# A change to a kernel

A Trainium2 kernel in raw Bass. Each change is traced through the code before it is run; then its result is given, and at the end why.

## The inputs

From the reference program:

~~~python
kernel_name = 'mk_recurrent_d2_jaxref_r8_72f45d'
~~~

The reference program's inputs, by name, type and shape:

~~~text
L0_attn_hidden_states: float32 [2, 1024, 256]
L0_attn_W_in: float32 [10304, 256]
L0_attn_conv_w: float32 [6144, 4]
L0_attn_conv_b: float32 [6144]
L0_attn_dt_bias: float32 [64]
L0_attn_A_log: float32 [64]
L0_attn_D: float32 [64]
L0_attn_norm_weight: float32 [4096]
L0_attn_W_out: float32 [256, 4096]
L0_ffn_SU_ug: float32 [256]
L0_ffn_SU_dp: float32 [1024]
L0_ffn_Wscale_ug: float32 [2048]
L0_ffn_Wscale_dp: float32 [256]
L0_ffn_W_up: float32 [1024, 256]
L0_ffn_W_gate: float32 [1024, 256]
L0_ffn_W_down: float32 [256, 1024]
L1_attn_Wq: float32 [256, 256]
L1_attn_bq: float32 [256]
L1_attn_Wk: float32 [256, 256]
L1_attn_bk: float32 [256]
L1_attn_Wv: float32 [256, 256]
L1_attn_bv: float32 [256]
L1_attn_Wo: float32 [256, 256]
L1_attn_bo: float32 [256]
L1_ffn_gate_w: float32 [16, 256]
L1_ffn_expert_gate_up: float32 [16, 352, 256]
L1_ffn_expert_down: float32 [16, 256, 176]
L1_ffn_shared_gate_up: float32 [1408, 256]
L1_ffn_shared_down: float32 [256, 704]
L1_ffn_shared_gate_vec: float32 [1, 256]
~~~

## The kernel

This version passes the check below. Parts that the changes do not touch are left out, as marked.

~~~python
import numpy as np
from contextlib import ExitStack
import concourse.bass as bass
from concourse import mybir
ACT = mybir.ActivationFunctionType
ALU = mybir.AluOpType
AX = mybir.AxisListType
F32 = mybir.dt.float32
F32R = mybir.dt.float32r
BF16 = mybir.dt.bfloat16
U32 = mybir.dt.uint32
P = 128
T = 2048
D = 256
# ... lines 15 to 19 left out
GX = GH * HP
INTER = H0 * HP
Q = 128
CPS = 1024 // Q
# ... lines 24 to 36 left out
    def bank(self, name, n=512, dt=F32):
# ... lines 38 to 47 left out
def from_one(eng, *sems, by=1):
    for sem in sems:
        eng.sem_inc(sem, by)
# ... lines 51 to 54 left out
def layernorm(nc, tag, X, x_dram, XH, XL, ident):
    with ExitStack() as ctx:
# ... lines 57 to 64 left out
        with nc.Block() as block:
# ... lines 66 to 76 left out
            def _(dve):
# ... lines 78 to 80 left out
                with dve.Fori(0, NT) as t:
# ... lines 82 to 94 left out
                with dve.Fori(0, NT // 2) as i:
# ... lines 96 to 104 left out
            def _(pe):
                from_one(pe, transposed)
                with pe.Fori(0, NT // 2) as i:
# ... lines 108 to 115 left out
            def _(act):
                with act.Fori(0, NT // 2) as i:
# ... lines 118 to 120 left out
def decay_tables(nc, w_dt, dt_bias, a_log, XH, XL, ident, TE1, TDT, TDTD, DCH, cs3):
    with ExitStack() as ctx:
# ... lines 123 to 135 left out
        with nc.Block() as block:
# ... lines 137 to 157 left out
            def _(pe):
# ... lines 159 to 165 left out
                with pe.Fori(0, NCH) as c:
# ... lines 167 to 172 left out
                for i in range(2):
                    pe.matmul(pd[i][:, :], last127[:, :],
                              TE1[:, :, :, :].rearrange("p g c h -> p (g c h)")[:, i * 512:(i + 1) * 512],
# ... lines 176 to 191 left out
            def _(dve):
# ... lines 193 to 200 left out
                then(dve.tensor_copy(wh[:, :, :], w[:, :, :]))
                then(dve.tensor_tensor(wl[:, :, :], w[:, :, :], wh[:, :, :].bitcast(F32), ALU.subtract))
                dve.wait_ge(a, 5)
                then(dve.tensor_scalar(aneg[:, :], aneg[:, :], -1.0, None, ALU.mult))
                then(dve.tensor_scalar(r[:, :], z[:, :], 0.0, None, ALU.max))
                then(dve.scalar_tensor_tensor(u[:, :], r[:, :], -2.0, z[:, :], ALU.mult, ALU.add))
                dve.wait_ge(a, 6)
                then(dve.tensor_scalar(u[:, :], e[:, :], 1.0, None, ALU.add))
                dve.wait_ge(a, 7)
                then(dve.tensor_scalar(z[:, :], u[:, :], 1.0, None, ALU.is_equal))
                then(dve.tensor_tensor(ln[:, :], ln[:, :], z[:, :], ALU.add))
                then(dve.scalar_tensor_tensor(u[:, :], u[:, :], -1.0, z[:, :], ALU.add, ALU.add))
                then(dve.reciprocal(u[:, :], u[:, :]))
                then(dve.tensor_tensor(e[:, :], e[:, :], ln[:, :], ALU.mult))
                then(dve.tensor_tensor(e[:, :], e[:, :], u[:, :], ALU.mult))
                then(dve.tensor_tensor(z[:, :], e[:, :], r[:, :], ALU.add))
                then(dve.memset(u[:, :], 1.0))
                then(dve.memset(u[:, :].rearrange("p (c q) -> p c q", q=Q)[:, :, 0:1], 0.0))
                then(dve.tensor_scalar(r[:, :], z[:, :], aneg[:, 0:1], None, ALU.mult))
                then(dve.tensor_tensor_scan(ln[:, :], u[:, :], r[:, :], 0.0, ALU.mult, ALU.add))
                cs_c = ln[:, :].rearrange("p (c q) -> p c q", q=Q)
                then(dve.tensor_tensor(r[:, :].rearrange("p (c q) -> p c q", q=Q),
                                       cs_c[:, :, Q - 1:Q].to_broadcast([P, NCH, Q]), cs_c, ALU.subtract))
                dve.wait_ge(a, 9)
                then(dve.tensor_copy(e[H0:P, :], z[H0:P, :]))
                then(dve.tensor_tensor(z[:, :], z[:, :], r[:, :], ALU.mult))
                then(dve.tensor_scalar(r[:, :].bitcast(U32), ln[:, :].bitcast(U32), 0xFFFF0000, None, ALU.bitwise_and))
                then(dve.tensor_tensor(ln[:, :], ln[:, :], r[:, :], ALU.subtract))
                then(dve.tensor_scalar(u[:, :].bitcast(U32), ln[:, :].bitcast(U32), 0xFFFF0000, None, ALU.bitwise_and))
                then(dve.tensor_tensor(ln[:, :], ln[:, :], u[:, :], ALU.subtract))
                with dve.Fori(0, NCH) as c:
                    dve.wait_ge(turned, c + 1)
                    dve.tensor_copy(st1[:, :], e[:, bass.ds(c * Q, Q)])
                    dve.tensor_copy(st2[:, :], z[:, bass.ds(c * Q, Q)]).then_inc(staged, 1)
                    dve.wait_ge(turned, c + 2)
                    for tab, at in ((TE1, 0), (TDT, 1), (TDTD, 2)):
                        last = dve.tensor_copy(tab[:, :, c, :],
                                               pt[:, at * H0:(at + 1) * H0].rearrange("p (g h) -> p g h", g=G0))
                    last.then_inc(kept, 1)
# ... lines 240 to 246 stand in the diff
          mask4, ident, TE1, TDT, TDTD, DCH, ACC):
    NIT = G0 * 2
    with ExitStack() as ctx:
        s = Scope(nc, ctx, "mix")
        w_raw = s.sb("w_raw", [P, KD, GX + 2 * N0 + GX])
        NXBC = GX + 2 * N0
        wx_hi, wx_lo = (s.sb(n, [P, KD, NXBC], F32R) for n in ("wx_hi", "wx_lo"))
        wg_hi, wg_lo = (s.sb(n, [P, 2, KD, GX], F32R) for n in ("wg_hi", "wg_lo"))
        wo_raw, wo = s.sb("wo_raw", [P, GX // P, D]), s.sb("wo", [P, 2, GX // P, D])
        xs = [[s.sb(f"xs{b}{part}", [P, KD, TB], F32R) for part in range(2)] for b in range(2)]
        cw, cb = s.sb("cw", [P, G0, NCT, 4]), s.sb("cb", [P, G0, NCT])
        nw, dsk = s.sb("nw", [P, INTER // P]), s.sb("dsk", [P, H0])
        xp = [s.sb(f"xp{j}", [P, TB + 3]) for j in range(2)]
        halo = s.sb("halo", [P, NCT, 3])
        cv = [s.sb(f"cv{j}", [P, NCT, TB]) for j in range(2)]
        cth = [s.sb(f"cth{j}", [P, TB]) for j in range(2)]
        xtok, xdt, xdtd, xd, sg, t1, y, gt = (
            [s.sb(f"{n}{j}", [P, GX]) for j in range(2)] for n in ("xtok", "xdt", "xdtd", "xd", "sg", "t1", "y", "gt"))
        btok = [s.sb(f"btok{j}", [P, N0]) for j in range(2)]
        lm = [s.sb(f"lm{j}", [P, GH, Q]) for j in range(2)]
        tg, junk, carry, decayed = (s.sb(n, [P, GX]) for n in ("tg", "junk", "carry", "decayed"))
        ss, rs = ([s.sb(f"{n}{j}", [P, 1]) for j in range(2)] for n in ("ss", "rs"))
        half, eps_sum, zero = s.sb("half", [P, 1]), s.sb("eps_sum", [P, 1]), s.sb("zero", [P, 1])
        rl = [s.sb(f"rl{j}", [27, GH, Q], BF16) for j in range(2)]
        ll = [s.sb(f"ll{j}", [27, Q], BF16) for j in range(2)]
        maskb, identb = s.sb("maskb", [P, 4 * Q], BF16), s.sb("identb", [P, P], BF16)
        pp, pxt, pmisc, pyos, pyd, pgt = (s.bank(n) for n in ("pp", "pxt", "pmisc", "pyos", "pyd", "pgt"))
        pd = s.bank("pd", 1024)
        tabs_in, const, made, self_v, made_v, halo_v = (
            s.sem(n) for n in ("tabs_in", "const", "made", "self_v", "made_v", "halo_v"))
        w_in_s, wx_split, wg_split, wo_split, pool_v = (
            s.sem(n) for n in ("w_in", "wx_split", "wg_split", "wo_split", "pool_v"))
        xs_in, cs_in = ([s.sem(f"{n}{j}") for j in range(2)] for n in ("xs_in", "cs_in"))
        (proj_done, xp_filled, pp_free, taps_done, cth_done, conv_done, xt_done, misc_done, d_done, gate_done,
         gt_done, op_done, yo_done, yd_done, s_done, xtok_ready, btok_ready, l_done, tg_done, sq_done, gts_done,
         m_done, sg_done, t1_done, t1x_done, y_done, z_done, carry_done, acc_done, xops_done, cd_done, rs_done) = (
            s.sem(n) for n in (
                "proj_done", "xp_filled", "pp_free", "taps_done", "cth_done", "conv_done", "xt_done", "misc_done",
                "d_done", "gate_done", "gt_done", "op_done", "yo_done", "yd_done", "s_done", "xtok_ready",
                "btok_ready", "l_done", "tg_done", "sq_done", "gts_done", "m_done", "sg_done", "t1_done", "t1x_done",
                "y_done", "z_done", "carry_done", "acc_done", "xops_done", "cd_done", "rs_done"))
        masks_f, rows_f, ones_f = junk, y[0], xp[0]
        hi_v, lo_v = (a.rearrange("(k p) t -> p k t", p=P) for a in (xs_hi, xs_lo))
        def heads(ap, it, j):
            flat = ap[:, :, :, :].rearrange("p g (b s) h -> p (g b) (s h)", b=2)
            return flat[:, it, j * GH:(j + 1) * GH].unsqueeze(2).to_broadcast([P, GH, HP])
        def by_head(ap):
            return ap[:, :].rearrange("p (h c) -> p h c", h=GH)
# ... lines 295 to 305 stand in the diff
                sp.dma_start(cw[:, :, :, :], conv_w).then_inc(tabs_in, 16)
                sp.dma_start(cb[:, :, :], conv_b).then_inc(tabs_in, 16)
                sp.dma_start(nw[:, :], norm_w).then_inc(tabs_in, 16)
                sp.dma_start(dsk[:, :], d_skip.partition_broadcast(P)).then_inc(tabs_in, 16)
                sp.dma_start(masks_f[:, :], mask4).then_inc(const, 16)
                sp.dma_start(rows_f[0:27, :], sel_rows[:, 0:512]).then_inc(const, 16)
                sp.dma_start(y[1][0:27, :], sel_rows[:, 512:1024]).then_inc(const, 16)
                sp.dma_start(ones_f[0:27, 0:Q], one_rows).then_inc(const, 16)
                def load_weights(it):
                    sp.dma_start(w_raw[:, :, :], w_in[it // 2]).then_inc(w_in_s, 16)
                    sp.dma_start(wo_raw[:, :, :], w_out[it // 2]).then_inc(w_in_s, 16)
                def load_xs(it, blk):
                    at = bass.ds((it % 2) * (T // 2) + blk * TB, TB)
                    sp.dma_start(xs[blk][0][:, :, :].bitcast(F32), hi_v[:, :, at]).then_inc(xs_in[blk], 16)
                    sp.dma_start(xs[blk][1][:, :, :].bitcast(F32), lo_v[:, :, at]).then_inc(xs_in[blk], 16)
                def load_cs(it, j):
                    g, at = it // 2, bass.ds((it % 2) * (T // 2) + j * Q, Q)
                    sp.dma_start(rl[j % 2][0:3, :, :], cs3[:, bass.ds(g * GH, GH), at]).then_inc(cs_in[j % 2], 16)
                    for i in range(3):
                        sp.dma_start(ll[j % 2][3 + i * GH:3 + (i + 1) * GH, :],
                                     cs3[i, bass.ds(g * GH, GH), at]).then_inc(cs_in[j % 2], 16)
                load_weights(0)
                load_xs(0, 0)
                load_xs(0, 1)
# ... lines 330 to 336 stand in the diff
                        if j == 1:
                            sp.wait_ge(wo_split, it + 1)
                            sp.wait_ge(wg_split, it + 1)
                            sp.wait_ge(wx_split, it + 1)
                            load_weights(it + 1)
                        if j == 5:
                            sp.wait_ge(gate_done, it * CPS + 5)
                            load_xs(it + 1, 0)
                    if not last:
                        sp.wait_ge(gate_done, it * CPS + 9)
                        load_xs(it + 1, 1)
                iterations(sp, body)
            @block.gpsimd
            def _(pool):
                from_one(pool, xops_done, t1x_done)
                from_one(pool, rs_done, by=2)
                def split_x(it):
                    pool.wait_ge(w_in_s, 32 * (it + 1))
                    pool.tensor_tensor(wx_hi[:, :, :], w_raw[:, :, 0:NXBC], zero[:, :].unsqueeze(2).to_broadcast([P, KD, NXBC]), ALU.add).then_inc(pool_v, 1)
                    pool.wait_ge(pool_v, 2 * it + 1)
                    pool.tensor_tensor(wx_lo[:, :, :], w_raw[:, :, 0:NXBC], wx_hi[:, :, :].bitcast(F32),
                                       ALU.subtract).then_inc(wx_split, 1)
                def split_g(it):
                    pool.wait_ge(w_in_s, 32 * (it + 1))
                    pool.tensor_tensor(wg_hi[:, it % 2, :, :], w_raw[:, :, NXBC:], zero[:, :].unsqueeze(2).to_broadcast([P, KD, GX]), ALU.add).then_inc(pool_v, 1)
                    pool.wait_ge(pool_v, 2 * it + 2)
                    pool.tensor_tensor(wg_lo[:, it % 2, :, :], w_raw[:, :, NXBC:], wg_hi[:, it % 2, :, :].bitcast(F32),
                                       ALU.subtract).then_inc(wg_split, 1)
                    pool.tensor_tensor(wo[:, it % 2, :, :], wo_raw[:, :, :],
                                       nw[:, bass.ds((it // 2) * (GX // P), GX // P)].unsqueeze(2).to_broadcast([P, GX // P, D]),
                                       ALU.mult).then_inc(wo_split, 1)
                pool.memset(half[:, :], -0.5).then_inc(self_v, 1)
                pool.memset(eps_sum[:, :], 4 * EPS * GX).then_inc(self_v, 1)
                pool.wait_ge(tabs_in, 64)
                pool.tensor_scalar(nw[:, :], nw[:, :], float(GX) ** 0.5, None, ALU.mult).then_inc(self_v, 1)
                pool.memset(zero[:, :], 0.0).then_inc(self_v, 1)
                pool.wait_ge(self_v, 4)
# ... lines 374 to 402 stand in the diff
                            pool.tensor_tensor(by_head(xd[o]), by_head(xtok[o]),
                                               dsk[:, bass.ds((it // 2) * GH, GH)].unsqueeze(2).to_broadcast([P, GH, HP]),
                                               ALU.mult).then_inc(xops_done, 1)
                            pool.wait_ge(xops_done, c8 + sl + 1)
                        if not last and sl == 3:
                            pool.wait_ge(proj_done, it * 12 + 12)
                            split_x(it + 1)
                        if not last and sl == 5:
                            pool.wait_ge(gate_done, c8)
                            pool.wait_ge(acc_done, c8)
                            split_g(it + 1)
                iterations(pool, body)
            @block.tensor
            def _(pe):
                from_one(pe, d_done, gate_done, gt_done, op_done, yd_done, xt_done, misc_done, yo_done, s_done)
                def project(m, wait_m, ct, blk):
                    pe.wait_ge(pp_free, wait_m)
                    for k in range(KD):
                        cols = slice(ct * P, (ct + 1) * P)
                        last_mm = matmul3(pe, pp[:, :], wx_hi[:, k, cols], wx_lo[:, k, cols], xs[blk][0][:, k, :],
                                          xs[blk][1][:, k, :], k == 0, k == KD - 1)
                    last_mm.then_inc(proj_done, 1)
                pe.wait_ge(wx_split, 1)
                pe.wait_ge(xs_in[0], 32)
                for ct in range(NCT):
# ... lines 428 to 440 stand in the diff
                        if sl < CPS:
# ... lines 442 to 457 stand in the diff
                            for h in range(GH):
                                last_mm = pe.matmul(pyd[:, h * HP:(h + 1) * HP], lm[j % 2][:, h, :],
                                                    xdt[j % 2][:, h * HP:(h + 1) * HP], start=True, stop=True)
                            last_mm.then_inc(yd_done, 1)
# ... lines 462 to 468 stand in the diff
                                last_mm = pe.matmul(bank, identb[:, :], maskb[:, :], start=False, stop=True)
                            last_mm.then_inc(d_done, 1)
                        if 0 <= j < CPS - 1:
                            pe.wait_ge(btok_ready, c8 + j + 1)
                            if j:
                                pe.wait_ge(t1_done, c7 + j)
                            else:
                                pe.wait_ge(t1_done, c7)
                            pe.matmul(pyos[:, :], btok[j % 2][:, :], xdtd[j % 2][:, :], start=True, stop=True).then_inc(s_done, 1)
                        if sl < CPS:
                            if sl == 0:
# ... lines 480 to 497 stand in the diff
                            last_mm.then_inc(gt_done, 1)
                        def tile(m, ct, blk):
                            if m == 0:
                                pe.wait_ge(xs_in[1], 32 * (it + 1))
                            if m == NCT:
                                pe.wait_ge(wx_split, it + 2)
                                pe.wait_ge(xs_in[0], 32 * (it + 2))
# ... lines 505 to 518 stand in the diff
                            tile(*t)
                iterations(pe, body)
            @block.scalar
            def _(act):
                from_one(act, xtok_ready, btok_ready, l_done, tg_done, sq_done, gts_done)
                def fill(it, done, m, ct, blk, g):
                    act.wait_ge(proj_done, done + 1)
                    if it is not None or ct >= 2:
                        act.wait_ge(taps_done, done - 1)
                    act.activation(xp[m % 2][:, 3:], pp[:, :], ACT.Copy).then_inc(xp_filled, 1)
                    if m < NCT and it is not None:
                        act.wait_ge(yd_done, it * CPS + 1)
                    elif it is not None:
                        act.wait_ge(s_done, it * (CPS - 1) + 5)
                    act.activation(cv[blk][:, ct, :], pp[:, :], ACT.Identity, bias=cb[:, g, ct:ct + 1],
                                   scale=cw[:, g, ct, 3:4]).then_inc(pp_free, 1)
                def squash(it, done, m, ct, blk):
                    act.wait_ge(taps_done, done + 1)
                    if it is not None or ct >= 2:
                        act.wait_ge(conv_done, done - 1)
                    act.activation(cth[m % 2][:, :], cv[blk][:, ct, :], ACT.Tanh).then_inc(cth_done, 1)
                act.wait_ge(made, 1)
                for ct in range(NCT):
# ... lines 542 to 573 stand in the diff
                        for m, ct, blk in tiles:
                            squash(it, it * 12 + 6 + m, m, ct, blk)
                iterations(act, body)
            @block.vector
            def _(dve):
                from_one(dve, m_done, sg_done, y_done, z_done, acc_done, t1_done, carry_done)
                dve.wait_ge(tabs_in, 64)
                dve.tensor_scalar(cw[:, :, :, :], cw[:, :, :, :], 0.5, None, ALU.mult).then_inc(made_v, 1)
                dve.tensor_scalar(cb[:, :, :], cb[:, :, :], 0.5, None, ALU.mult).then_inc(made_v, 1)
                dve.memset(ACC[:, :, :], 0.0).then_inc(made_v, 1)
                dve.wait_ge(const, 64)
                dve.tensor_copy(maskb[:, :], masks_f[:, :]).then_inc(made_v, 1)
                dve.tensor_copy(identb[:, :], ident[:, :]).then_inc(made_v, 1)
                for o in range(2):
                    dve.tensor_copy(ll[o][:, :], ones_f[0:27, 0:Q]).then_inc(made_v, 1)
                    dve.tensor_copy(rl[o][:, 0:4, :].rearrange("p h l -> p (h l)"), y[0][0:27, :]).then_inc(made_v, 1)
                    dve.tensor_copy(rl[o][:, 4:8, :].rearrange("p h l -> p (h l)"), y[1][0:27, :]).then_inc(made_v, 1)
                dve.wait_ge(made_v, 11)
                dve.memset(halo[:, :, :], 0.0).then_inc(made, 1)
                dve.wait_ge(made, 1)
                def taps(done, m, ct, blk, g):
                    o, c = m % 2, cv[blk][:, ct, :]
                    if blk == 0:
                        dve.memset(xp[o][:, 0:3], 0.0).then_inc(halo_v, 1)
                    else:
                        dve.tensor_copy(xp[o][:, 0:3], halo[:, ct, :]).then_inc(halo_v, 1)
                    dve.wait_ge(halo_v, 4 * done + 1)
                    dve.wait_ge(xp_filled, done + 1)
                    dve.wait_ge(pp_free, done + 1)
                    for i, k in enumerate((2, 1)):
                        dve.scalar_tensor_tensor(c, xp[o][:, k:k + TB], cw[:, g, ct, k:k + 1], c, ALU.mult,
                                                 ALU.add).then_inc(halo_v, 1)
                        dve.wait_ge(halo_v, 4 * done + 2 + i)
                    dve.tensor_copy(halo[:, ct, :], xp[o][:, TB:]).then_inc(halo_v, 1)
                    dve.scalar_tensor_tensor(c, xp[o][:, 0:TB], cw[:, g, ct, 0:1], c, ALU.mult, ALU.add).then_inc(taps_done, 1)
                    dve.wait_ge(halo_v, 4 * done + 4)
                def finish(done, m, ct, blk):
                    c = cv[blk][:, ct, :]
                    dve.wait_ge(cth_done, done + 1)
                    dve.scalar_tensor_tensor(c, cth[m % 2][:, :], 1.0, c, ALU.add, ALU.mult).then_inc(conv_done, 1)
                for ct in range(NCT):
# ... lines 615 to 634 stand in the diff
                            dve.tensor_tensor(y[o][:, :], y[o][:, :], sg[o][:, :], ALU.mult).then_inc(z_done, 1)
# ... lines 636 to 647 stand in the diff
                            dve.wait_ge(btok_ready, c8 + sl + 1)
                            dve.tensor_tensor(lm[o][:, :, :], lm[o][:, :, :],
# ... lines 650 to 667 stand in the diff
                        for m, ct, blk in tiles:
                            finish(it * 12 + 6 + m, m, ct, blk)
                iterations(dve, body)
def fold_ffn0(nc, wug, wd, su_ug, su_dp, wscale_ug, wscale_dp, h128, wug_dram, wd_dram):
    KI = HID0 // P
    with ExitStack() as ctx:
        s = Scope(nc, ctx, "fold")
        w_in, w_out = s.sb("w_in", [P, KD, 2 * HID0]), s.sb("w_out", [P, KD, 2 * HID0])
        d_in, d_out = s.sb("d_in", [P, KI, D]), s.sb("d_out", [P, KI, D])
        had = s.sb("had", [P, 2, P])
        su, sd = s.sb("su", [P, KD]), s.sb("sd", [P, KI])
        sc_ug, sc_dp = s.sb("sc_ug", [P, 2 * HID0]), s.sb("sc_dp", [P, D])
        ps = [s.bank(f"ps{i}") for i in range(4)]
        ld, made, mm, used, stored = (s.sem(n) for n in ("ld", "made", "mm", "used", "stored"))
        NU = KD * 4
        with nc.Block() as block:
            @block.sync
            def _(sp):
                sp.dma_start(w_in[:, :, :], wug.rearrange("(k p) n -> p k n", p=P)).then_inc(ld, 16)
                sp.dma_start(d_in[:, :, :], wd.rearrange("(k p) n -> p k n", p=P)).then_inc(ld, 16)
                sp.dma_start(had[:, 0, :], h128).then_inc(ld, 16)
                sp.dma_start(su[:, :], su_ug).then_inc(ld, 16)
                sp.dma_start(sd[:, :], su_dp).then_inc(ld, 16)
                sp.dma_start(sc_ug[:, :], wscale_ug.partition_broadcast(P)).then_inc(ld, 16)
                sp.dma_start(sc_dp[:, :], wscale_dp.partition_broadcast(P)).then_inc(ld, 16)
                sp.wait_ge(used, NU)
                sp.dma_start(wug_dram.rearrange("(k p) n -> p k n", p=P), w_out[:, :, :]).then_inc(stored, 16)
                sp.wait_ge(used, NU + KI)
                sp.dma_start(wd_dram.rearrange("(k p) n -> p k n", p=P), d_out[:, :, :]).then_inc(stored, 16)
                sp.wait_ge(stored, 32)
            @block.vector
            def _(dve):
                dve.wait_ge(ld, 112)
                dve.tensor_scalar(had[:, 1, :], had[:, 0, :], -1.0, None, ALU.mult).then_inc(made, 1)
                dve.tensor_scalar(su[:, :], su[:, :], 1.0 / D ** 0.5, None, ALU.mult).then_inc(made, 1)
                dve.tensor_scalar(sd[:, :], sd[:, :], 0.5 / HID0 ** 0.5, None, ALU.mult).then_inc(made, 1)
                dve.wait_ge(made, 3)
                for u in range(NU):
                    k, n = divmod(u, 4)
# ... lines 707 to 733 left out
def glu(nc, tag, hid, wgu, wd, XH, XL, OUT, cw3=None, sel=None):
    NB = T // TB
    UPI = 2 * NB
    with ExitStack() as ctx:
# ... lines 738 to 760 left out
        with nc.Block() as block:
            @block.sync
            def _(sp):
                with sp.Fori(0, NI) as i:
# ... lines 765 to 773 left out
            def _(pool):
# ... lines 775 to 796 left out
                def body(i, last):
                    lo_parts(i * UPI + 1, units()[:NB + 1])
                    if not last:
                        cut_tile(i + 1, 0)
                    lo_parts(i * UPI + 1, units()[NB + 1:])
                    if not last:
                        cut_tile(i + 1, 1)
                with pool.Fori(0, NI - 1) as i:
                    body(i, False)
                body(NI - 1, True)
            @block.tensor
            def _(pe):
# ... lines 809 to 832 left out
                def body(i):
                    gate_up(i, *us[0])
                    for u in range(1, UPI):
                        gate_up(i, *us[u])
                        down(i, *us[u - 1])
                    down(i, *us[-1])
                with pe.Fori(0, NI) as i:
                    body(i)
            @block.scalar
            def _(act):
# ... lines 843 to 851 left out
                with act.Fori(0, NI) as i:
# ... lines 853 to 856 left out
            def _(dve):
# ... lines 858 to 876 left out
                with dve.Fori(0, NI) as i:
# ... lines 878 to 912 left out
        before = s.sb("before", [P, E, E])
# ... lines 914 to 1094 left out
def attention(nc, q3, k3, V, a_sum, a_total, ident, mask_kq):
# ... lines 1096 to 1113 left out
    with ExitStack() as ctx:
# ... lines 1115 to 1135 left out
        def groups(eng, step):
            for a in range(AHEAD):
                step(0, a, lambda lag: a >= lag, a)
            with eng.Fori(1, GROUPS - 1) as i:
                for a in range(AHEAD):
                    step(i, a, lambda lag: True, i * AHEAD + a)
            for a in range(AHEAD):
                step(GROUPS - 1, a, lambda lag: a < lag, (GROUPS - 1) * AHEAD + a)
        with nc.Block() as block:
            @block.sync
            def _(sp):
# ... lines 1147 to 1154 left out
                def step(i, a, has, n):
                    if has(0):
                        if not isinstance(n, int):
                            sp.wait_ge(st_done, NE * (n - AHEAD + 1))
                        load(n, a)
                    if has(2):
                        m, o = n - 2, a % 2
                        if not isinstance(n, int) or n >= 4:
# ... lines 1163 to 1174 left out
            def _(pe):
                pe.wait_ge(made, 1)
                def step(i, a, has, n):
                    later = not isinstance(n, int) or n > 0
                    if has(0):
                        pe.wait_ge(loaded[a], 16 * LOADS * (i + 1))
                    for k in range(QT):
# ... lines 1182 to 1193 left out
                        for g, (kt, half, q0, q1, _) in enumerate(EXPS if has(2) else ()):
# ... lines 1195 to 1199 left out
                            if g >= 3 or not isinstance(n, int) or n > 2:
# ... lines 1201 to 1207 left out
                        if has(1) and k == 3:
                            if not isinstance(n, int) or n > 1:
# ... lines 1210 to 1212 left out
                        for kt, half, q0, q1, at in SUMS[SHARE[k]:SHARE[k + 1]] if has(3) else ():
                            m = n - 3
                            if kt == 0:
# ... lines 1216 to 1218 left out
                                if not isinstance(n, int) or n > 3:
# ... lines 1220 to 1228 left out
            def _(dve):
# ... lines 1230 to 1238 left out
                def step(i, a, has, n):
                    if has(0):
# ... lines 1241 to 1248 left out
                        if not isinstance(n, int) or n > 0:
# ... lines 1250 to 1260 left out
            def _(act):
# ... lines 1262 to 1266 left out
                def step(i, a, has, n):
                    for k in range(QT):
                        for g, (kt, half, q0, q1, at) in enumerate(EXPS if has(2) else ()):
# ... lines 1270 to 1273 left out
                            if g == 0 and (not isinstance(n, int) or n > 3):
# ... lines 1275 to 1278 left out
                        if has(3) and k == 5:
                            keep(n - 3, (a + 1) % 2, 0, isinstance(n, int) and n < 5)
                        if has(1) and k == 3:
                            b = (a - 1) % AHEAD
                            if not isinstance(n, int) or n > AHEAD:
# ... lines 1284 to 1291 left out
def attention_out(nc, wo, bo, a_sum, a_total, r_total, S1):
    NB = T // TB
    with ExitStack() as ctx:
# ... lines 1295 to 1299 left out
        py = [s.bank(f"py{a}") for a in range(4)]
# ... lines 1301 to 1303 left out
        with nc.Block() as block:
            @block.sync
            def _(sp):
# ... lines 1307 to 1309 left out
                sp.dma_start(w[:, :, :], wo.rearrange("(k p) n -> p k n", p=P)).then_inc(ld, 16)
# ... lines 1311 to 1366 left out
def build(nc, x, w_dt, w_in, conv_w, conv_b, dt_bias, a_log, d_skip, norm_w, w_out, wug0, wd0, su_ug, su_dp,
          wscale_ug, wscale_dp, wqk, wv, bqk, bv, wo, bo, w_route, wgu1, wd1, c_ident, c_mask4, c_mask_qk,
# ... lines 1369 to 1377 left out
    with ExitStack() as top:
# ... lines 1379 to 1418 left out
        attention_out(nc, wo, bo, a_sum, a_total, r_total, S1)
        combine(nc, "sum1", X, S1, F1)
        transfer(nc, "out", [(out.rearrange("(n p) d -> p n d", p=P), X[:, :, :])])
def lay_out(i):
# ... lines 1423 to 1453 left out
    return dict(
# ... lines 1455 to 1467 left out
        wo=c(a1["Wo"].T), bo=a1["bo"],
# ... lines 1469 to 1483 left out
~~~

## The check

Each version is built for the chip and then run in the instruction-level simulator with its race detector on. The run must end, and the outputs must be finite and agree with the reference within bounds. A version can fail by a data race, a semaphore race, a deadlock, NaN or inf, wrong values, a read of memory that it has not written, or a refusal by the build. The simulator fills memory that was never written with NaN and refuses most reads of bytes that still belong to an earlier tile.

## Change 1, to the kernel above

~~~diff
--- before.py
+++ after.py
@@ -240,7 +240,7 @@
                 for i in range(2):
                     dve.wait_ge(mm, 5 + i)
                     dve.tensor_copy(DCH[:, :, :, :].rearrange("p g c h -> p (g c h)")[:, i * 512:(i + 1) * 512], pd[i][:, :])
-TILES_AT = {0: (0, 1), 1: (2, 3), 2: (4, 5), 4: (6,), 5: (7, 8), 6: (9, 10), 7: (11,)}
+TILES_AT = {0: (0,), 1: (1, 2), 2: (3, 4, 5), 4: (6,), 5: (7, 8), 6: (9, 10), 7: (11,)}
 NX = 4
 CT_B, CT_C, NCT = 4, 5, 6
 def mixer(nc, w_in, conv_w, conv_b, d_skip, norm_w, w_out, xs_hi, xs_lo, cs3, sel_rows, one_rows,
@@ -295,11 +295,19 @@
         def tiles_of(slot):
             return [(m, m % NCT, 1 if m < NCT else 0) for m in TILES_AT.get(slot, ())]
         def slots(last):
-            return [(sl, [t for t in tiles_of(sl) if not (last and t[0] >= NCT)]) for sl in range(CPS + 2)]
+            return [(sl, [t for t in tiles_of(sl) if not (last and t[0] >= NCT)]) for sl in range(CPS + 2 * last)]
         def iterations(eng, body):
-            with eng.Fori(0, NIT - 1) as it:
+            body(0, False)
+            with eng.Fori(1, NIT - 1) as it:
                 body(it, False)
             body(NIT - 1, True)
+        def chunk(it, slot, lag):
+            j = slot - lag
+            if j < 0:
+                return (it, -1) if isinstance(it, int) and it == 0 else (it - 1, j + CPS)
+            return it, j if j < CPS else -1
+        def counts(it):
+            return it * CPS + 1, it * (CPS - 1) + 1
         with nc.Block() as block:
             @block.sync
             def _(sp):
@@ -330,7 +338,7 @@
                 sp.wait_ge(made, 1)
                 def body(it, last):
                     for j in range(CPS):
-                        sp.wait_ge(d_done, it * CPS + 1 + max(0, j - 1))
+                        sp.wait_ge(d_done, it * CPS + j)
                         load_cs(it, j)
                         if last:
                             continue
@@ -374,29 +382,31 @@
                 split_x(0)
                 split_g(0)
                 def body(it, last):
-                    c8, c7 = it * CPS + 1, it * (CPS - 1) + 1
                     for sl, _ in slots(last):
-                        j = sl - 1
-                        if 1 <= j < CPS:
+                        jt, j = chunk(it, sl, 1)
+                        c8, c7 = counts(jt)
+                        if j > 0:
                             if j < CPS - 1:
                                 pool.wait_ge(carry_done, c7 + j)
-                                pool.tensor_tensor(by_head(decayed), by_head(carry), heads(DCH, it, j),
+                                pool.tensor_tensor(by_head(decayed), by_head(carry), heads(DCH, jt, j),
                                                    ALU.mult).then_inc(cd_done, 1)
                             pool.wait_ge(t1_done, c7 + j)
                             pool.tensor_tensor(t1[j % 2][:, :], t1[j % 2][:, :], xd[j % 2][:, :], ALU.add).then_inc(t1x_done, 1)
-                        j = sl - 2
-                        if 0 <= j < CPS:
+                        jt, j = chunk(it, sl, 2)
+                        c8, c7 = counts(jt)
+                        if j >= 0:
                             pool.wait_ge(sq_done, c8 + j + 1)
-                            pool.wait_ge(acc_done, c8 + max(0, j - 1))
+                            pool.wait_ge(acc_done, c8 + j - 1)
                             pool.tensor_tensor(rs[j % 2][:, :], ss[j % 2][:, :], eps_sum[:, :], ALU.add).then_inc(rs_done, 1)
                             pool.wait_ge(rs_done, 2 * (c8 + j) + 1)
                             pool.tensor_tensor(rs[j % 2][:, :], rs[j % 2][:, :], half[:, :], ALU.pow).then_inc(rs_done, 1)
+                        c8, c7 = counts(it)
                         if sl < CPS:
                             o = sl % 2
                             pool.wait_ge(xtok_ready, c8 + sl + 1)
                             pool.wait_ge(s_done, c7 + max(0, sl - 1))
-                            pool.wait_ge(yd_done, c8 + max(0, sl - 1))
-                            pool.wait_ge(y_done, c8 + max(0, sl - 1))
+                            pool.wait_ge(yd_done, c8 + sl - 1)
+                            pool.wait_ge(y_done, c8 + sl - 1)
                             pool.tensor_tensor(by_head(xdt[o]), by_head(xtok[o]), heads(TDT, it, sl), ALU.mult)
                             if sl < CPS - 1:
                                 pool.tensor_tensor(by_head(xdtd[o]), by_head(xtok[o]), heads(TDTD, it, sl), ALU.mult)
@@ -428,13 +438,14 @@
                     project(ct, ct, ct, 0)
                 pe.wait_ge(made, 1)
                 def body(it, last):
-                    c8, c7 = it * CPS + 1, it * (CPS - 1) + 1
                     def at(j):
                         return cv[j // 4], slice((j % 4) * Q, (j % 4 + 1) * Q), j % 2
                     for sl, tiles in slots(last):
-                        live = min(sl + 1, CPS)
-                        j = sl - 1
-                        if 1 <= j < CPS:
+                        a8, a7 = counts(it)
+                        live = a8 + min(sl + 1, CPS)
+                        jt, j = chunk(it, sl, 1)
+                        c8, c7 = counts(jt)
+                        if j > 0:
                             c, cols, o = at(j)
                             pe.wait_ge(carry_done, c7 + j)
                             pe.matmul(pyos[:, :], c[:, CT_C, cols], carry[:, :], start=True, stop=True).then_inc(yo_done, 1)
@@ -442,16 +453,17 @@
                             c, cols, o = at(sl)
                             if sl % 4 == 0:
                                 pe.wait_ge(conv_done, it * 12 + (6 if sl == 0 else 12))
-                            pe.wait_ge(gts_done, c8 + max(0, sl - 2))
+                            if j >= 0:
+                                pe.wait_ge(gts_done, a8 + sl - 2)
                             for k in range(NX):
                                 last_mm = pe.transpose(pxt[:, k * P:(k + 1) * P], c[:, k, cols], ident[:, :])
                             last_mm.then_inc(xt_done, 1)
-                            pe.wait_ge(btok_ready, c8 + sl)
-                            pe.wait_ge(m_done, c8 + sl)
+                            pe.wait_ge(btok_ready, a8 + sl)
+                            pe.wait_ge(m_done, a8 + sl)
                             pe.transpose(pmisc[:, 0:N0], c[:, CT_B, cols], ident[:, :])
                             pe.matmul(pmisc[:, N0:N0 + Q], c[:, CT_B, cols], c[:, CT_C, cols], start=True,
                                       stop=True).then_inc(misc_done, 1)
-                        if 0 <= j < CPS:
+                        if j >= 0:
                             pe.wait_ge(m_done, c8 + j + 1)
                             pe.wait_ge(xops_done, c8 + j + 1)
                             pe.wait_ge(y_done, c8 + j)
@@ -462,7 +474,7 @@
                         if sl < CPS:
                             o = sl % 2
                             pe.wait_ge(cs_in[o], 64 * (it * 4 + sl // 2 + 1))
-                            pe.wait_ge(l_done, c8 + sl)
+                            pe.wait_ge(l_done, a8 + sl)
                             for i in range(2):
                                 bank = pd[:, i * 512:(i + 1) * 512]
                                 pe.matmul(bank, ll[o][:, :], rl[o][:, 4 * i:4 * i + 4, :], start=True, stop=False)
@@ -480,18 +492,20 @@
                                 pe.wait_ge(wg_split, it + 1)
                             if sl == 4:
                                 pe.wait_ge(xs_in[1], 32 * (it + 1))
-                            pe.wait_ge(acc_done, c8 + max(0, sl - 2))
-                            pe.wait_ge(sg_done, c8 + sl)
+                            if j >= 0:
+                                pe.wait_ge(acc_done, a8 + sl - 2)
+                            pe.wait_ge(sg_done, a8 + sl)
                             b = sl // 4
                             rows = slice((sl % 4) * Q, (sl % 4 + 1) * Q)
                             for k in range(KD):
                                 last_mm = matmul3(pe, pgt[:, :], xs[b][0][:, k, rows], xs[b][1][:, k, rows],
                                                   wg_hi[:, it % 2, k, :], wg_lo[:, it % 2, k, :], k == 0, k == KD - 1)
                             last_mm.then_inc(gate_done, 1)
-                        j = sl - 2
-                        if 0 <= j < CPS:
+                        jt, j = chunk(it, sl, 2)
+                        c8, c7 = counts(jt)
+                        if j >= 0:
                             pe.wait_ge(z_done, c8 + j + 1)
-                            pe.wait_ge(xtok_ready, c8 + live)
+                            pe.wait_ge(xtok_ready, live)
                             pe.wait_ge(gts_done, c8 + j)
                             for k in range(NX):
                                 last_mm = pe.transpose(pxt[:, k * P:(k + 1) * P], y[j % 2][:, k * P:(k + 1) * P], ident[:, :])
@@ -505,14 +519,14 @@
                             project(m, it * 12 + 6 + m, ct, blk)
                         if tiles:
                             tile(*tiles[0])
-                        if 0 <= j < CPS:
+                        if j >= 0:
                             pe.wait_ge(gts_done, c8 + j + 1)
-                            pe.wait_ge(sg_done, c8 + live)
+                            pe.wait_ge(sg_done, live)
                             pe.wait_ge(acc_done, c8 + j)
                             if j == 0:
-                                pe.wait_ge(wo_split, it + 1)
+                                pe.wait_ge(wo_split, jt + 1)
                             for k in range(NX):
-                                last_mm = pe.matmul(pgt[:, 0:D], gt[j % 2][:, k * P:(k + 1) * P], wo[:, it % 2, k, :],
+                                last_mm = pe.matmul(pgt[:, 0:D], gt[j % 2][:, k * P:(k + 1) * P], wo[:, jt % 2, k, :],
                                                     start=k == 0, stop=k == NX - 1)
                             last_mm.then_inc(op_done, 1)
                         for t in tiles[1:]:
@@ -542,32 +556,33 @@
                     fill(None, ct, ct, ct, 0, 0)
                     squash(None, ct, ct, ct, 0)
                 def body(it, last):
-                    c8, c7 = it * CPS + 1, it * (CPS - 1) + 1
                     for sl, tiles in slots(last):
                         o = sl % 2
-                        j = sl - 2
+                        c8, c7 = counts(it)
                         if sl < CPS:
                             act.wait_ge(xt_done, c8 + sl + 1)
-                            act.wait_ge(xops_done, c8 + max(0, sl - 1))
+                            act.wait_ge(xops_done, c8 + sl - 1)
                             act.activation(xtok[o][:, :], pxt[:, :], ACT.Copy).then_inc(xtok_ready, 1)
                             act.wait_ge(misc_done, c8 + sl + 1)
                             act.wait_ge(s_done, c7 + max(0, sl - 1))
                             act.activation(btok[o][:, :], pmisc[:, 0:N0], ACT.Copy).then_inc(btok_ready, 1)
                             act.wait_ge(d_done, c8 + sl + 1)
-                            act.wait_ge(yd_done, c8 + max(0, sl - 1))
+                            act.wait_ge(yd_done, c8 + sl - 1)
                             act.activation(lm[o][:, :, :].rearrange("p h l -> p (h l)"), pd[:, :], ACT.Exp).then_inc(l_done, 1)
-                        if 0 <= j < CPS:
-                            act.wait_ge(z_done, c8 + j + 1)
-                            act.wait_ge(rs_done, 2 * (c8 + max(0, j - 1)))
-                            act.wait_ge(sq_done, c8 + j)
+                        jt, j = chunk(it, sl, 2)
+                        j8, _ = counts(jt)
+                        if j >= 0:
+                            act.wait_ge(z_done, j8 + j + 1)
+                            act.wait_ge(rs_done, 2 * (j8 + j - 1))
+                            act.wait_ge(sq_done, j8 + j)
                             act.activation(junk[:, :], y[j % 2][:, :], ACT.Square, accum_out=ss[j % 2][:, :]).then_inc(sq_done, 1)
                         if sl < CPS:
                             act.wait_ge(gate_done, c8 + sl + 1)
                             act.wait_ge(sg_done, c8 + sl)
                             act.activation(tg[:, :], pgt[:, :], ACT.Tanh, scale=0.5).then_inc(tg_done, 1)
-                        if 0 <= j < CPS:
-                            act.wait_ge(gt_done, c8 + j + 1)
-                            act.wait_ge(op_done, c8 + max(0, j - 1))
+                        if j >= 0:
+                            act.wait_ge(gt_done, j8 + j + 1)
+                            act.wait_ge(op_done, j8 + j - 1)
                             act.activation(gt[j % 2][:, :], pxt[:, :], ACT.Copy).then_inc(gts_done, 1)
                         for m, ct, blk in tiles:
                             fill(it, it * 12 + 6 + m, m, ct, blk, (it if m < NCT else it + 1) // 2)
@@ -615,20 +630,20 @@
                     taps(ct, ct, ct, 0, 0)
                     finish(ct, ct, ct, 0)
                 def body(it, last):
-                    c8, c7 = it * CPS + 1, it * (CPS - 1) + 1
                     for sl, tiles in slots(last):
-                        j = sl - 1
+                        jt, j = chunk(it, sl, 1)
+                        c8, c7 = counts(jt)
                         o = j % 2
-                        if 0 <= j < CPS:
+                        if j >= 0:
                             if j:
                                 dve.wait_ge(yo_done, c7 + j)
-                                dve.wait_ge(y_done, c8 + max(0, j - 1))
-                                dve.tensor_tensor(by_head(t1[o]), by_head(pyos), heads(TE1, it, j), ALU.mult).then_inc(t1_done, 1)
+                                dve.wait_ge(y_done, c8 + j - 1)
+                                dve.tensor_tensor(by_head(t1[o]), by_head(pyos), heads(TE1, jt, j), ALU.mult).then_inc(t1_done, 1)
                                 dve.wait_ge(t1x_done, c7 + j)
                             dve.wait_ge(xops_done, c8 + j + 1)
                             dve.wait_ge(yd_done, c8 + j + 1)
-                            dve.wait_ge(gt_done, c8 + max(0, j - 1))
-                            dve.wait_ge(sq_done, c8 + max(0, j - 1))
+                            dve.wait_ge(gt_done, c8 + j - 1)
+                            dve.wait_ge(sq_done, c8 + j - 1)
                             dve.tensor_tensor(y[o][:, :], pyd[:, :], (t1 if j else xd)[o][:, :], ALU.add).then_inc(y_done, 1)
                             dve.wait_ge(y_done, c8 + j + 1)
                             dve.wait_ge(sg_done, c8 + j + 1)
@@ -636,12 +651,13 @@
                         if 0 <= j < CPS - 1:
                             dve.wait_ge(s_done, c7 + j + 1)
                             if j:
-                                dve.wait_ge(cd_done, it * (CPS - 2) + j)
+                                dve.wait_ge(cd_done, jt * (CPS - 2) + j)
                                 dve.tensor_tensor(carry[:, :], decayed[:, :], pyos[:, :], ALU.add).then_inc(carry_done, 1)
                             else:
                                 dve.wait_ge(yo_done, c7)
                                 dve.wait_ge(carry_done, c7)
                                 dve.tensor_copy(carry[:, :], pyos[:, :]).then_inc(carry_done, 1)
+                        c8, c7 = counts(it)
                         if sl < CPS:
                             o = sl % 2
                             dve.wait_ge(l_done, c8 + sl + 1)
@@ -650,18 +666,19 @@
                                               pmisc[:, N0:N0 + Q].unsqueeze(1).to_broadcast([P, GH, Q]),
                                               ALU.mult).then_inc(m_done, 1)
                             dve.wait_ge(tg_done, c8 + sl + 1)
-                            dve.wait_ge(z_done, c8 + max(0, sl - 1))
+                            dve.wait_ge(z_done, c8 + sl - 1)
                             dve.scalar_tensor_tensor(sg[o][:, :], tg[:, :], 1.0, pgt[:, :], ALU.add, ALU.mult).then_inc(sg_done, 1)
                         def tap(m, ct, blk):
                             taps(it * 12 + 6 + m, m, ct, blk, (it if m < NCT else it + 1) // 2)
                         if tiles:
                             tap(*tiles[0])
-                        j = sl - 2
-                        if 0 <= j < CPS:
+                        jt, j = chunk(it, sl, 2)
+                        c8, c7 = counts(jt)
+                        if j >= 0:
                             dve.wait_ge(op_done, c8 + j + 1)
                             dve.wait_ge(rs_done, 2 * (c8 + j + 1))
                             dve.wait_ge(acc_done, c8 + j)
-                            row = ACC[:, (it % 2) * CPS + j, :]
+                            row = ACC[:, (jt % 2) * CPS + j, :]
                             dve.scalar_tensor_tensor(row, pgt[:, 0:D], rs[j % 2][:, 0:1], row, ALU.mult, ALU.add).then_inc(acc_done, 1)
                         for t in tiles[1:]:
                             tap(*t)
~~~

### Trace

1. Hunks in order.
 - `TILES_AT`: slot 0 keeps tile 0 only; slot 1 gets (1, 2); slot 2 gets (3, 4, 5).
 - `slots`, `iterations`, `chunk`, `counts`: 8 slots per iteration, 10 on the last; iteration 0 is peeled; lagged chunks run in the next iteration's slots 0 and 1.
 - sync: `d_done` threshold before `load_cs` (rl, ll).
 - gpsimd: chunk indices for DCH, decayed, t1, rs; `yd_done` and `y_done` thresholds.
 - tensor: pyos, pxt, pmisc, pgt waits; `gts_done` and `acc_done` now stand under `if j >= 0`; wo is indexed by `jt % 2`.
 - scalar: thresholds for xtok, lm, junk/ss, gt.
 - vector: t1, y, carry, sg, ACC with `jt`.

2. `chunk`. Slot 0 gives (it-1, 7) for lag 1 and (it-1, 6) for lag 2; slot 1 gives (it, 0) and (it-1, 7). Iteration 0 gives -1 instead. On the last iteration slot 8 gives 7 and 6, and slot 9 gives -1 and 7. Every chunk is met exactly once, so counts add up.

3. sync. `sp.wait_ge(d_done, it * CPS + j)`: `d_done` starts at 1, so the value it*8+j means global chunks up to it*8+j-2 are done. That chunk is the earlier user of `rl[j % 2]` and `ll[j % 2]`. At it=0, j=0 and 1 the thresholds 0 and 1 are free, as those buffers are filled before `made`. The reuse is covered.

4. pyos and carry at the seam. Chunk 7's yo runs in slot 0 after `carry_done` it*7+8 (with jt as its it), which is the seventh carry. Slot 1 writes s of chunk 0 after `t1_done, c7`, which counts all seven t1 of the earlier iteration, chunk 7 included. DVE's copy into carry waits `yo_done, c7`, again including chunk 7. `cd_done` uses jt*6+j for j 1 to 6. These orders hold.

5. cv at the seam. Does tile 0 in slot 0 overwrite `cv[1]` while chunk 7 still reads its C columns? `fill` waits `yd_done, it * CPS + 1`, which counts chunk 7's yd, issued after its yo on TensorE. The Trainium skill (TensorE) says matmuls start and complete in program order, so yo is done. Tiles 6 and up wait `s_done` it*7+5, chunk 3's. Closed.

6. Weights. `split_g(it + 1)` in slot 5 waits `acc_done, c8`, so every output product of it-1 is done before the same half of wo is rewritten; DVE reaches that count in slot 1. `split_x(it+1)` in slot 3 waits `proj_done` it*12+12, met by tile 5 in slot 2. No cycle there.

7. Deadlock over three tiles in slot 2: `fill` of tile 5 needs taps of tile 3, which is DVE's first tap, before its `op_done` wait. TensorE issues the output product after tile 3 and before tiles 4 and 5. `finish` comes after all taps, and `squash` after all fills. The chain advances.

8. pxt in steady state. At slot sl the previous contents are the gate transpose of global chunk G-3, where G = it*8+sl; `gts_done, a8 + sl - 2` counts exactly that. That transpose itself waited `xtok_ready, live`, so the earlier x transpose had been copied out. Slots with a lag-2 chunk are fine.

9. pxt in iteration 0, where no lag-2 chunk exists in slots 0 and 1. Who orders the slot-1 transposes into pxt after ACT's copy `act.activation(xtok[o][:, :], pxt[:, :], ACT.Copy)` of chunk 0? TensorE, slot 0, a8 = 1: x transposes into pxt raise `xt_done` to 2. The waits after that are:
 - `btok_ready` 1 and `m_done` 1, met by `from_one`.
 - `cs_in[0]` 64, from DMA.
 - `l_done` 1, met at the start.
 - `wg_split` 1, from the prologue.
 - `acc_done` skipped since j = -1; `sg_done` 1, met at the start.
 - tile 0: `xs_in[1]` 32, from DMA, and `project(m, it * 12 + 6 + m, ...)`, that is `pp_free` 6, met by the six prologue fills.

 Slot 1 then has j = 0: no yo; `sl % 4` is 1, so no `conv_done` wait; `gts_done` threshold is 1+1-2 = 0. The four `pe.transpose(pxt...)` follow. `btok_ready` 2 and `m_done` 2 come only after them.

10. What ordered this before? With `0: (0, 1)`, tile 1 in slot 0 waited `pp_free` 7. That increment comes from ACT's fill of tile 0, which follows the xtok copy on ACT's strict FIFO queue. The change moves tile 1 to slot 1, after the x transposes, and that ordering is gone. No printed wait replaces it: `xtok_ready` is waited on by TensorE only in the lag-2 branch, absent here.

11. Does a third engine close it indirectly? The DMAs behind `cs_in[0]` and `xs_in[1]` depend on earlier events only. `wg_split` 1 precedes the pool's body. So ACT's read of pxt (all 512 columns, one bank) and TensorE's slot-1 write are unordered. The Trainium skill on PSUM says two engines on one bank × quadrant collide and must be semaphore-guarded.

12. Slot 2 of iteration 0: tile 2 in slot 1 waits `pp_free` 8, the fill of tile 1, which ACT issues after xtok of chunk 1. That boundary is ordered, so the gap is the single passage from slot 0 to slot 1.

13. Weighing. Values would probably survive, since TensorE has the mask and gate matmuls between the two transposes and ACT is likely to copy meanwhile; but that is timing, not order. Counts, seams and indices elsewhere close, and no cycle was found. The forecast is a report by the race detector on pxt, in iteration 0, between ACT's copy of chunk 0 and TensorE's transposes of chunk 1.

Verdict before the run: it fails with a data race (chance of passing: 10 in 100).

### Result

The version failed with a data race.

~~~text
PsumBankConflict: PSUM bank conflict (core 0): PE WRITE(mix_pxt) and the earlier Activation READ(mix_pxt) both use PSUM bank 1, partitions 0-31, and nothing orders them: the earlier instruction is Activation instruction #100 and engine PE is only synchronized with Activation instructions through #99.
Prior Instruction I-3925 : ACT Activation wait:S[mix_xops_done]>=0 out=[dt.float32@mix_xtok0_set:[[512, 128], [1, 512]]] in=[dt.float32@mix_pxt_set:[[512, 128], [1, 512]], 0, 1, 0] func=ActivationFunctionType.Copy  update:S[mix_xtok_ready]++1
Current Instruction I-2250 :  PE Matmult wait:S[mix_gts_done]>=0 out=[dt.float32@mix_pxt_set:[[512, 128], [1, 128]]] in=[dt.float32@all_ident_set:[[128, 128], [1, 128]], dt.float32@mix_cv0_set+128:[[3072, 128], [1, 128]]] start_tensor_calc=True stop_tensor_calc=True is_transpose=True tile_size=(128, 128) tile_position=(0, 0) 
~~~

## Trying a fix

Steps 9 to 11 found this fault: PE's WRITE(mix_pxt), waiting only for mix_gts_done >= 0, meets Activation instruction #100, the copy into mix_xtok0. PE is synchronized only through #99, because tile 1's `pp_free` wait left slot 0 of iteration 0.

~~~diff
--- before.py
+++ after.py
@@ -456,4 +456,5 @@
                             if j >= 0:
                                 pe.wait_ge(gts_done, a8 + sl - 2)
+                            pe.wait_ge(xtok_ready, a8 + sl)
                             for k in range(NX):
                                 last_mm = pe.transpose(pxt[:, k * P:(k + 1) * P], c[:, k, cols], ident[:, :])
~~~

`xtok_ready` starts at 1, so `a8 + sl` counts exactly the copies of all earlier chunks: 1 in the first slot, 2 before the failing transposes. Each such copy depends on the preceding slot's `xt_done` and older `xops_done`, so no cycle appears. The pmisc, pd and pgt writes retain their `m_done`, `l_done` and `sg_done` guards. The remaining risk is a seam fault hidden behind this first report. Chance of passing: 88 in 100.

The patched version passed the check.

The run confirms that the missing order on `pxt` was the only fault that the check finds in this change; the patched version was not run on a chip. The patch cures the fault. Its wait adds order only at slot 1 of iteration 0: slot 2 already has the `pp_free` 8 wait, and later slots follow a `live` wait. It gives up only the unsafe overlap of chunk 0's copy with chunk 1's transposes, and the change stands.

## Why change 1 failed

The deciding rule is in the Trainium skill's page on PSUM: two engines on one bank × quadrant must be ordered by a semaphore, and ScalarE's queue is strict FIFO. Before the change, tile 1 in slot 0 waited for the fill of tile 0, which ACT issues after the `xtok` copy. The old `gts_done` threshold in slot 1 was 1, met by `from_one`, so it did not order this copy either.

On a chip. The kernel could fail there: an overlap raises `PSUM_COLLISION` with wrong reads, and a late copy would read chunk 1's data (not run).

The trace in hindsight. The forecast was right. Steps 9 and 10 decided it, and they hold. The result settles step 11's question whether another engine closes the gap: none does. Step 13's remark that values "would probably survive" is an untested guess about timing. Step 12's claim that the next boundary is ordered follows from the printed `pp_free` 8 wait, but the passing run does not test it alone, because the patched version's `xtok_ready` wait guards that boundary too.

To carry over. When work is moved between slots of a software pipeline, list the waits that move with it and check, especially in the first iteration where lagged branches are skipped, whether one of them was the only order between two engines' accesses to one PSUM bank, or between a buffer's reader and its next writer.
